# A change to a kernel

A Trainium2 kernel in raw Bass. Each change is traced through the code before it is run; then its result is given, and at the end why.

## The inputs

From the reference program:

~~~python
kernel_name = 'mk_flamingo_gated_d2_seqx_r4_4ac92a'
~~~

The reference program's inputs, by name, type and shape:

~~~text
x: float32 [8, 256, 256]
ctx_1024: float32 [8, 120, 256]
mask_Bx1xS2_bk0: bool [8, 1, 120]
mask_SxS2_fk0: float32 [256, 120]
mask_BxS2_bf0: bool [8, 120]
g_xattn: float32 [2]
g_ffn: float32 [2]
L0_xattn_Wq: float32 [256, 256]
L0_xattn_bq: float32 [256]
L0_xattn_Wk: float32 [256, 256]
L0_xattn_bk: float32 [256]
L0_xattn_Wv: float32 [256, 256]
L0_xattn_bv: float32 [256]
L0_xattn_Wo: float32 [256, 256]
L0_xattn_bo: float32 [256]
L0_ffn_Wq: float32 [16, 64, 256]
L0_ffn_Wk: float32 [16, 64, 256]
L0_ffn_Wv: float32 [8, 64, 256]
L0_ffn_Ws: float32 [16, 8, 256]
L0_ffn_Wd: float32 [16, 8, 256]
L0_ffn_Wo: float32 [8, 256, 64]
L1_xattn_W_q: float32 [256, 256]
L1_xattn_b_q: float32 [256]
L1_xattn_W_k: float32 [256, 256]
L1_xattn_b_k: float32 [256]
L1_xattn_W_v: float32 [256, 256]
L1_xattn_b_v: float32 [256]
L1_xattn_W_o: float32 [256, 256]
L1_xattn_b_o: float32 [256]
L1_ffn_Wg: float32 [256, 12]
L1_ffn_Wup: float32 [12, 256, 1024]
L1_ffn_bup: float32 [12, 1024]
L1_ffn_Wdown: float32 [12, 1024, 256]
L1_ffn_bdown: float32 [12, 256]
~~~

## The kernel

This version passes the check below. Parts that the changes do not touch are left out, as marked.

~~~python
from contextlib import ExitStack
import numpy as np
import concourse.bass as bass
from concourse import mybir
from concourse.alu_op_type import AluOpType as ALU
ACT = mybir.ActivationFunctionType
AX_X = mybir.AxisListType.X
F32 = mybir.dt.float32
F16 = mybir.dt.float16
BF16 = mybir.dt.bfloat16
I32 = mybir.dt.int32
U8 = mybir.dt.uint8
P = 128
SPLIT = 64.0
UNSPLIT = 1.0 / SPLIT ** 2
# ... lines 16 to 21 left out
B, SQ, D = 8, 256, 256
SK = 120
H = 16
DK = D // H
DH = 64
E0 = 8
E1, TOP1, HID = 12, 3, 1024
TILES = B * SQ // P
TPB = SQ // P
C = D // P
class Chain:
    def __init__(self, eng, sem, per=0, turn=0):
        self.eng, self.sem, self.base, self.per, self.n = eng, sem, turn * per, per, 0
# ... lines 35 to 37 left out
    def __call__(self, instruction):
        self.count(instruction)
        self.eng.wait_ge(self.sem, self.base + self.n)
# ... lines 41 to 44 left out
def bcast_mid(ap, n):
    return ap.unsqueeze(1).to_broadcast([ap.shape[0], n, ap.shape[1]])
def matmul3(pe, out, terms):
    last = None
# ... lines 49 to 51 left out
        last = pe.matmul(out, lhs[1], rhs[0], start=False, stop=(n == len(terms) - 1))
# ... lines 53 to 76 left out
SETUP_BANKS = 4
STRAIGHT_AFTER = 11
def setup_stage(nc, a, s):
    with ExitStack() as ctx:
        sb = lambda name, shape, dt=F32: ctx.enter_context(nc.sbuf_tensor(name, shape, dt))
        sem = lambda name: ctx.enter_context(nc.semaphore(name))
# ... lines 83 to 88 left out
        rows = sb("bias_rows", [8, P])
# ... lines 90 to 92 left out
        ps = ctx.enter_context(nc.psum_tensor("setup_psum", [P, SETUP_BANKS + 1, 512], F32))
        x_loaded = [sem(f"x_loaded{i}") for i in range(2)]
# ... lines 95 to 120 left out
        def _(sp):
            x = a["x"].rearrange("b (t p) d -> p (b t) d", p=P)
            n = TILES // 2
            for i in range(2):
                sp.dma_start(s.x[:, n * i:n * i + n, :], x[:, n * i:n * i + n, :]).then_inc(x_loaded[i], 16)
# ... lines 126 to 130 left out
        def _(act):
# ... lines 132 to 140 left out
            for g, (_, dst, _) in enumerate(groups):
                act.wait_ge(transposed, g + 1)
                act.activation(flat(dst[0]), ps[:, g % SETUP_BANKS, :], ACT.Copy, scale=SPLIT).then_inc(hi_made, 1)
                if g == STRAIGHT_AFTER:
                    act.wait_ge(w_loaded[6], 64)
                    for n in range(4):
                        act.activation(s.w0[n][:, 0], raw0[n][:], ACT.Copy, scale=SPLIT).then_inc(act_step, 1)
                    act.wait_ge(w_loaded[7], 16)
                    act.activation(s.wg[:, 0], rawwg[:], ACT.Copy, scale=SPLIT).then_inc(act_step, 1)
# ... lines 150 to 152 left out
        def _(pool):
            chain = Chain(pool, pool_step)
            chain(pool.memset(s.ident[:], 0.0))
            pool.affine_select(out=s.ident[:], in_=s.ident[:], compare_op=ALU.not_equal, fill=1.0, base=0,
                               pattern=[[-1, P]], channel_multiplier=1).then_inc(ident_made, 1)
# ... lines 158 to 164 left out
            for n, k in enumerate(("L0_xattn_bq", "L0_xattn_bk", "L1_xattn_b_q", "L1_xattn_b_k")):
                pool.dma_start(rows[2 * n:2 * n + 2, :], b2(k)).then_inc(small_loaded, 16)
# ... lines 167 to 174 left out
            pool.dma_start(s.bdown[:], a["L1_ffn_bdown"]).then_inc(small_loaded, 16)
            pool.dma_start(s.causal[:], a["mask_SxS2_fk0"].rearrange("(t p) k -> p t k", p=P)).then_inc(small_loaded, 16)
        @block.tensor
        def _(pe):
# ... lines 179 to 188 left out
            pe.transpose(ps[:, SETUP_BANKS, 8:8 + E1 * 8], rowsu[:], s.ident[0:E1 * 8, 0:E1 * 8]).then_inc(transposed, 1)
        @block.vector
        def _(dve):
# ... lines 192 to 194 left out
            for g, (_, dst, _) in enumerate(groups):
                if g < TILES:
                    if g % (TILES // 2) == 0:
                        dve.wait_ge(x_loaded[g // (TILES // 2)], 16)
# ... lines 199 to 222 left out
            for n in range(3):
                limb = bf16_part(left)
                left -= limb
                chain(dve.tensor_scalar(s.limb[:, n:n + 1], s.row_f[:], float(n), limb, ALU.is_equal, ALU.mult))
            chain(dve.tensor_reduce(s.first[:], s.limb[:], AX_X, ALU.add))
            dve.tensor_copy(s.mask_w[:, 1], s.first[:].to_broadcast([P, P]))
            dve.tensor_copy(s.ident_b[:], s.ident[:])
# ... lines 230 to 233 left out
            dve.tensor_scalar(s.tgu[:], s.tg[:], UNSPLIT, None, ALU.mult)
# ... lines 235 to 239 left out
def run_slots(eng, slot, drains):
    slot(0, 0, 0)
    slot(1, 0, 1)
    with eng.Fori(1, B // 2 - 1) as i:
        slot(2 * i, i, 0)
        slot(2 * i + 1, i, 1)
    slot(B - 2, B // 2 - 1, 0)
    slot(B - 1, B // 2 - 1, 1)
    for k in range(drains):
        slot(B + k, B // 2 + k // 2, k % 2)
# ... lines 250 to 262 left out
def xattn_stage(nc, a, s, layer):
    t = f"x{layer}_"
    w = (s.w0, s.w1)[layer]
    with ExitStack() as ctx:
        sb = lambda name, shape, dt=F32: ctx.enter_context(nc.sbuf_tensor(t + name, shape, dt))
        sem = lambda name: ctx.enter_context(nc.semaphore(t + name))
        two = lambda name, shape, dt=F32: [sb(f"{name}{i}", shape, dt) for i in range(2)]
        c_in = two("ctx", [SK, D])
        m_in = two("mask", [P, SK], U8)
        xn = two("xn", [P, TPB, D])
        xt = two("xt", [P, 2, C, SQ], F16)
        ct = two("ct", [P, 2, C, SK], F16)
        qf, kf = two("qf", [P, C, SQ]), two("kf", [P, C, SK])
        qt = two("qt", [P, 2, C, SQ], F16)
        ks = two("ks", [P, 2, C, SK], F16)
        km = two("km", [P, 2, C, 2, SK], F16)
        vf = two("vf", [SK, D])
        va = two("va", [SK, 2, H, DK + 1], F16)
        mb = two("mb", [P, SK], BF16)
        keep = two("keep", [P, SK])
        live = two("live", [P, 1])
        mx = two("mx", [P, HG])
        pr = two("pr", [P, HG, SK])
        pt = two("pt", [SK, 2, HG, P], F16)
# ... lines 287 to 289 left out
        zeros = sb("zeros", [P, WIDE])
        ps = ctx.enter_context(nc.psum_tensor(t + "ps", [P, 8, 512], F32))
        front, back = ps[:, 0, :], ps[:, 1, :]
        S = lambda u: ps[:, 2 + u % 2, 0:HG * SK].rearrange("p (h k) -> p h k", h=HG)
        PT = lambda u: ps[0:SK, 4 + u % 2, :].rearrange("p (h q) -> p h q", h=HG)
        O = lambda ti: ps[:, 6 + ti, 0:H * (DK + 1)].rearrange("p (h d) -> p h d", h=H)
# ... lines 296 to 315 left out
        rows_zeroed = sem("rows_zeroed") if layer == 1 else None
        step = sem("step")
        block = ctx.enter_context(nc.Block())
# ... lines 319 to 326 left out
        def _(sp):
            masks = (a["mask_Bx1xS2_bk0"].rearrange("b o k -> b (o k)"), a["mask_BxS2_bf0"])[layer]
            for b in range(B):
                if b >= 2:
                    sp.wait_ge(load_free, b - 1)
                sp.dma_start(c_in[b % 2][:], a["ctx_1024"][b]).then_inc(loaded[b % 2], 16)
# ... lines 333 to 339 stand in the diff
            chain = Chain(pool, ones_set)
            for par in range(2):
                chain(pool.memset(va[par][:, 0, :, DK:DK + 1], 1.0))
                chain(pool.memset(va[par][:, 1, :, DK:DK + 1], 0.0))
            chain(pool.memset(zeros[:], 0.0))
            chain(pool.memset(zeros[:, D:D + 1].bitcast(I32), TOKENS))
        @block.scalar
        def _(act):
            def evacuate(b, j):
                par = b % 2
                act.wait_ge(front_ready, XA_FRONT * b + j + 1)
                if j == XN_T:
                    ins = act.activation(xt[par][:, 0].rearrange("p c q -> p (c q)"), front, ACT.Copy, scale=SPLIT)
                elif j == CTX_T:
                    ins = act.activation(ct[par][:, 0].rearrange("p c k -> p (c k)"), front[:, 0:C * SK], ACT.Copy, scale=SPLIT)
                elif j == Q_T:
                    for to in (qf[par], qt[par][:, 0]):
                        for m in range(C):
                            ins = act.activation(to[:, m, :], front[:, m * SQ:(m + 1) * SQ], ACT.Identity,
                                                 bias=s.bqk[:, 4 * layer + m:4 * layer + m + 1], scale=UNSPLIT)
                else:
                    for m in range(C):
                        ins = act.activation(kf[par][:, m, :], front[:, m * SK:(m + 1) * SK], ACT.Identity,
                                             bias=s.bqk[:, 4 * layer + 2 + m:4 * layer + 3 + m], scale=UNSPLIT / DK ** 0.5)
                ins.then_inc(act_front, 1)
            def spread_keys(b):
                par = b % 2
                act.wait_ge(front_done, XA_FRONT_CREDIT + XA_FRONT * b + K_T + 1)
                for i in range(2):
                    ins = act.activation(km[par][:].rearrange("p l m h k -> p (l m) h k")[:, :, i, :],
                                         ks[par][:].rearrange("p l m k -> p (l m) k"), ACT.Copy, scale=s.odd_of[:, i:i + 1])
                ins.then_inc(km_ready, 1)
            def exps(b, u):
# ... lines 373 to 376 left out
                for h in range(HG):
                    ins = act.activation(pr[u % 2][:, h, :], S(u)[:, h, :], ACT.Exp, bias=mx[u % 2][:, h:h + 1])
                ins.then_inc(p_ready, 1)
            def pt_part(b, u):
# ... lines 381 to 384 left out
                act.activation(pt[u % 2][:, 0], PT(u), ACT.Copy, scale=SPLIT).then_inc(pt_hi, 1)
            def back_hi(b, ti):
                act.wait_ge(back_ready, BACK * b + 2 * ti + 1)
                act.activation(cnt[:, ti, 0], back[:, 0:D].rearrange("p (c q) -> p c q", c=C),
                               ACT.Copy).then_inc(act_back, 1)
# ... lines 390 to 407 left out
        def _(pe):
            pair = lambda ap, c, lo, n: tuple(ap[:, hl, c, lo:lo + n] for hl in range(2))
            def project(b, j):
                par = b % 2
                pe.wait_ge(front_done, XA_FRONT * b + j + 1)
                if j == XN_T:
                    pe.wait_ge(xn_ready, b + 1)
                    for c in range(C):
                        for ti in range(TPB):
                            last = pe.transpose(front[:, c * SQ + ti * P:c * SQ + (ti + 1) * P],
                                                xn[par][:, ti, c * P:(c + 1) * P], s.ident[:])
                elif j == CTX_T:
                    pe.wait_ge(loaded[par], 32 * (b // 2 + 1))
                    for c in range(C):
                        last = pe.transpose(front[:, c * SK:(c + 1) * SK], c_in[par][:, c * P:(c + 1) * P],
                                            s.ident[0:SK, 0:SK])
                elif j == V_:
                    last = matmul3(pe, front[0:SK, 0:D], [(pair(ct[par], c, 0, SK), pair(w[2], c, 0, D)) for c in range(C)])
                else:
                    wj, src, n = (w[0], xt[par], SQ) if j == Q_T else (w[1], ct[par], SK)
# ... lines 428 to 431 left out
            def score(b, u):
# ... lines 433 to 439 left out
                rows = slice(ROWS32 * r, ROWS32 * r + ROWS32)
                first = True
                if layer == 1:
                    for limb in range(3):
                        pe.matmul(S(u), s.ident_b[:], bcast_mid(s.causal_b[:, ti, limb, :], HG), start=first, stop=False)
                        first = False
                pe.matmul(S(u), s.mask_w[rows, layer, :], bcast_mid(mb[par][rows, :], HG), start=first, stop=False)
                for m in range(C):
                    for n, (ql, kl) in enumerate(((0, 0), (0, 1), (1, 0))):
                        last = pe.matmul(S(u)[:, 2 * m:2 * m + 2, :], qt[par][rows, ql, m, ti * P:ti * P + P],
# ... lines 450 to 512 left out
        def _(dve):
# ... lines 514 to 517 left out
            def normalised_x(b):
                for ti in range(TPB):
                    tile = TPB * b + ti
                    ins = dve.tensor_scalar(xn[b % 2][:, ti, :], s.x[:, tile, :], s.mv[:, tile, 0:1], s.rstd[:, tile:tile + 1],
                                            ALU.subtract, ALU.mult)
                ins.then_inc(xn_ready, 1)
# ... lines 524 to 587 left out
            def update(b, ti):
                j, tile = BACK * b + 2 * ti + 1, TPB * b + ti
                dve.wait_ge(back_ready, j + 1)
                dve.scalar_tensor_tensor(s.x[:, tile, :], back[:, 0:D], s.tgu[:, layer:layer + 1], s.x[:, tile, :],
                                         ALU.mult, ALU.add).then_inc(back_done, 1)
# ... lines 593 to 657 left out
SPREAD = 4
# ... lines 659 to 661 left out
def ffn_stage(nc, a, s):
# ... lines 663 to 668 left out
    with ExitStack() as ctx:
        sb = lambda name, shape, dt=F32: ctx.enter_context(nc.sbuf_tensor(t + name, shape, dt))
        sem = lambda name: ctx.enter_context(nc.semaphore(t + name))
        two = lambda name, shape, dt=F32: [sb(f"{name}{i}", shape, dt) for i in range(2)]
        xn = sb("xn", [P, TPB, D])
        xt = two("xt", [P, 2, C, SQ], F16)
# ... lines 675 to 701 left out
        ps = ctx.enter_context(nc.psum_tensor(t + "ps", [P, 8, 512], F32))
        bank = lambda use: ps[:, USE[use] % 2, :]
        S = lambda h: ps[:, 2 + h % 2, :].rearrange("p (t k) -> p t k", t=TPB)
# ... lines 705 to 736 left out
        def parts_of(use):
# ... lines 738 to 744 left out
            rows = v_row[:, SPREAD * r:SPREAD * r + SPREAD].rearrange("p g x c -> p (g x) c")
            return rows[:, :, 0:DH], rows[:, :, VW:VW + DH], 1.0 / SPLIT
        @block.sync
        def _(sp):
# ... lines 749 to 811 left out
            def slot(b, half, par):
                if b >= 1:
                    mask_back(b - 1, 1 - par)
                if b < B - 1:
                    values_out(b + 1)
                if b >= 1:
                    for ti in range(TPB):
                        heads_out(b - 1, ti)
                if b < B - 1:
                    values_back(b + 1)
                if b >= 1:
                    for ti in range(TPB):
                        heads_back(b - 1, ti)
                if b < B - 1:
                    mixes_out(b + 1, 1 - par)
                    mixes_back(b + 1)
                    for ti in range(TPB):
                        head_values(b + 1, 1 - par, ti)
# ... lines 830 to 832 left out
        def _(pool):
# ... lines 834 to 842 left out
            def rows(b):
# ... lines 844 to 858 left out
        def _(act):
# ... lines 860 to 866 left out
            def high(b, j):
# ... lines 868 to 871 left out
                if what == F_XN:
                    ins = act.activation(xt[b % 2][:, 0].rearrange("p c q -> p (c q)"), front, ACT.Copy, scale=SPLIT)
                elif what == F_GATES:
                    act.activation(g[:].rearrange("p a e -> p (a e)"), front, ACT.Copy, scale=UNSPLIT)
                    act.activation(mix[:], front.rearrange("p (t v h e) -> p t v h e", t=TPB, v=2, h=H)[:, :, 0],
                                   ACT.Exp, scale=-UNSPLIT).then_inc(act_high, 1)
                    return
                else:
# ... lines 880 to 884 left out
                    ins = act.activation(to, front.rearrange("p (a c) -> p a c", a=to.shape[1]), ACT.Copy, scale=scale)
                ins.then_inc(act_high, 1)
            def exps(b, h):
# ... lines 888 to 891 left out
                for ti in range(TPB):
                    ins = act.activation(pr[h % 2][:, ti, :], S(h)[:, ti, :], ACT.Exp, bias=nb[h % 2][:, ti:ti + 1])
                ins.then_inc(p_ready, 1)
            def heads_hi(b, ti):
# ... lines 896 to 898 left out
                act.activation(at_row[:, ti, :, 0:DH], at[:, ti].rearrange("p h x d -> p (h x) d"), ACT.Copy).then_inc(at_hi, 1)
            def back_hi(b, ti):
                use = b, (F_Z, ti)
                act.wait_ge(front_ready, USE[use] + 1)
                act.activation(zt[:, 0].rearrange("p c q -> p (c q)"), bank(use), ACT.Copy).then_inc(act_high, 1)
# ... lines 904 to 920 left out
        def _(pe):
            pair = lambda ap, c, lo, n: tuple(ap[:, hl, c, lo:lo + n] for hl in range(2))
            def score(b, h):
# ... lines 924 to 928 left out
                rows = slice(DH * (h % 2), DH * (h % 2) + DH)
# ... lines 930 to 1050 left out
        def _(dve):
# ... lines 1052 to 1090 left out
            def normalised_x(b):
                for ti in range(TPB):
                    tile = TPB * b + ti
                    ins = dve.tensor_scalar(xn[:, ti, :], s.x[:, tile, :], s.mv[:, tile, 0:1], s.rstd[:, tile:tile + 1],
                                            ALU.subtract, ALU.mult)
                ins.then_inc(xn_ready, 1)
# ... lines 1097 to 1146 left out
            def update(b, ti):
                use, tile = (b, (F_OUT, ti)), TPB * b + ti
                dve.wait_ge(front_ready, USE[use] + 1)
                dve.scalar_tensor_tensor(s.x[:, tile, :], bank(use)[:, 0:D], s.tgu[:, 2:3], s.x[:, tile, :],
                                         ALU.mult, ALU.add).then_inc(out_done, 1)
# ... lines 1152 to 1206 left out
BT = TPB * P
NB = (TOP1 * TILES * P + E1 * (BT - 1)) // BT
CHOICES = TOP1 * TILES
UP_PAIRS = M // 2
LAST_TURN = (NB - 4) // 2
# ... lines 1212 to 1225 stand in the diff
    with eng.Fori(1, LAST_TURN) as i:
        slot(2 * i + 1, 1, i)
        slot(2 * i + 2, 0, i + 1)
    for j in range(2 * LAST_TURN + 1, NB):
        slot(j, j % 2, j // 2)
def moe_stage(nc, a, s, out):
    t = "m_"
    rows_in = s.rows_in
    with ExitStack() as ctx:
        sb = lambda name, shape, dt=F32: ctx.enter_context(nc.sbuf_tensor(t + name, shape, dt))
# ... lines 1236 to 1255 stand in the diff
        self.uraw, self.draw, self.us, self.dsp, self.bue = uraw, draw, us, dsp, bue
        self.u_loaded = [sem(f"u_loaded{i}") for i in range(2)]
        self.d_loaded = [sem(f"d_loaded{i}") for i in range(2)]
        self.up_hi, self.up_split = sem("up_hi"), sem("up_split")
        self.down_hi, self.down_split = sem("down_hi"), sem("down_split")
        self.u_ready, self.y_ready = sem("u_ready"), sem("y_ready")
    def load_up(self, sp, j, par, turn=0, first=False):
        e = sp.value_load(self.expert_of[0:1, bass.ds(j, 1)], min_val=0, max_val=E1 - 1)
        if not first:
            sp.wait_ge(self.up_split, j + 1)
        sp.dma_start(self.uraw[par][:],
                     self.a["L1_ffn_Wup"][bass.ds(e, 1)].rearrange("o (c p) h -> (o p) c h", p=P)).then_inc(self.u_loaded[par], 16)
    def load_down(self, sp, j, par, turn=0, first=False):
        e = sp.value_load(self.expert_of[0:1, bass.ds(j, 1)], min_val=0, max_val=E1 - 1)
        if not first:
            sp.wait_ge(self.down_split, j + 1)
        sp.dma_start(self.draw[par][:],
                     self.a["L1_ffn_Wdown"][bass.ds(e, 1)].rearrange("o (m p) d -> (o p) m d", p=P)).then_inc(self.d_loaded[par], 16)
    def split_up_hi(self, act, j, par, turn, first=False):
        act.wait_ge(self.u_loaded[par], 16 * (turn + 1))
        if not first:
            act.wait_ge(self.u_ready, UP_PAIRS * (j + 1))
        act.activation(self.us[par][:, 0], self.uraw[par][:], ACT.Copy, scale=SPLIT).then_inc(self.up_hi, 1)
    def split_down_hi(self, act, j, par, turn, first=False):
        act.wait_ge(self.d_loaded[par], 16 * (turn + 1))
        if not first:
            act.wait_ge(self.y_ready, TPB * (j + 1))
        act.activation(self.dsp[par][:, 0], self.draw[par][:], ACT.Copy, scale=SPLIT).then_inc(self.down_hi, 1)
    def split_up_lo(self, dve, j, par, turn=0):
        e = dve.value_load(self.expert_of[0:1, bass.ds(j, 1)], min_val=0, max_val=E1 - 1)
        dve.tensor_copy(self.bue[par][:].unsqueeze(1), self.s.bup[:, bass.ds(e, 1), :])
        dve.wait_ge(self.up_hi, j + 1)
        dve.scalar_tensor_tensor(self.us[par][:, 1], self.uraw[par][:], SPLIT, self.us[par][:, 0],
                                 ALU.mult, ALU.subtract).then_inc(self.up_split, 1)
    def split_down_lo(self, dve, j, par, turn=0):
# ... lines 1291 to 1297 stand in the diff
        sem("cw_exp"), sem("cwt_ready"), sem("cwt_done"), sem("b_ready"), sem("b_done"))
    dve_step = sem("dve_step")
    cw_ready, shifted = sem("cw_ready"), sem("shifted")
# ... lines 1301 to 1309 stand in the diff
        token = sb("token", [P, TILES], I32)
        g, work, hit = (sb(n, [P, TILES, E1]) for n in ("g", "work", "hit"))
        chosen = sb("chosen", [P, TOP1, TILES, E1])
        picked = sb("picked", [P, TOP1, TILES, E1])
        sel, cw = sb("sel", [P, TILES, E1]), sb("cw", [P, TILES, E1])
        cw_out = xn[:, :, D + 1:D + META]
        sel16 = sb("sel16", [P, TILES, E1], F16)
        before, ones = sb("before", [P, P], F16), sb("ones", [P, P], F16)
        place = sb("place", [P, TILES, E1])
# ... lines 1319 to 1325 stand in the diff
        tr = lambda k: ps[:, k % 2, :]
# ... lines 1327 to 1351 stand in the diff
            for j in range(2):
                weights.load_down(sp, j, j, first=True)
            sp.wait_ge(b_done, TILES)
            sp.dma_start(out.rearrange("b (t p) d -> p (b t) d", p=P), s.x[:]).then_inc(out_based, 16)
            sp.wait_ge(out_based, 16)
        @block.scalar
        def _(act):
            for k in range(B):
                act.wait_ge(tr_ready, k + 1)
                if k >= 2:
                    act.wait_ge(gate_done, k - 1)
                act.activation(xt[k % 2][:, 0], tr(k).rearrange("p (c q) -> p c q", c=C),
                               ACT.Copy, scale=SPLIT).then_inc(tr_hi, 1)
            act.wait_ge(shifted, 1)
# ... lines 1366 to 1372 stand in the diff
        @block.tensor
        def _(pe):
            def gate(k):
                pe.wait_ge(tr_done, k + 1)
                for ti in range(TPB):
                    last = matmul3(pe, G[:, TPB * k + ti, :],
                                   [(tuple(xt[k % 2][:, hl, c, ti * P:(ti + 1) * P] for hl in range(2)),
                                     tuple(s.wg[:, hl, c, :] for hl in range(2))) for c in range(C)])
                last.then_inc(gate_done, 1)
            for k in range(B):
# ... lines 1383 to 1385 left out
                for c in range(C):
                    for ti in range(TPB):
                        last = pe.transpose(tr(k)[:, c * SQ + ti * P:c * SQ + (ti + 1) * P],
                                            xn[:, TPB * k + ti, c * P:(c + 1) * P], s.ident[:])
                last.then_inc(tr_ready, 1)
# ... lines 1391 to 1397 stand in the diff
                pe.matmul(RANK[:, tile + 1:, :], ones[:], bcast_mid(sel16[:, tile, :], TILES - 1 - tile),
                          start=False, stop=(tile == TILES - 2))
            for tile in range(TILES):
# ... lines 1401 to 1417 stand in the diff
            dve.scalar_tensor_tensor(xt[k % 2][:, 1], tr(k).rearrange("p (c q) -> p c q", c=C),
                                     SPLIT, xt[k % 2][:, 0], ALU.mult, ALU.subtract).then_inc(tr_done, 1)
        @block.vector
        def _(dve):
            chain = Chain(dve, dve_step)
            dve.sem_inc(weights.up_split, 2)
            dve.sem_inc(weights.down_split, 2)
            for k in range(B):
                for ti in range(TPB):
                    tile = TPB * k + ti
                    ins = dve.tensor_scalar(xn[:, tile, 0:D], s.x[:, tile, :], s.mv[:, tile, 0:1],
                                            s.rstd[:, tile:tile + 1], ALU.subtract, ALU.mult)
                ins.then_inc(xn_ready, 1)
# ... lines 1431 to 1434 left out
            chain(dve.tensor_scalar(g[:], G, UNSPLIT, None, ALU.mult))
            src = g[:]
            for r in range(TOP1):
                most = top[:, min(r, 1), :]
                chain(dve.tensor_reduce(most, src, AX_X, ALU.max))
                chain(dve.tensor_tensor(hit[:], src, bcast(most, E1), ALU.is_equal))
                chain(dve.tensor_tensor(hit[:], hit[:], bcast_mid(s.rank[:], TILES), ALU.mult))
                chain(dve.tensor_reduce(top[:, 2, :], hit[:], AX_X, ALU.max))
                chain(dve.tensor_tensor(chosen[:, r], hit[:], bcast(top[:, 2, :], E1), ALU.is_equal))
                if r < TOP1 - 1:
                    chain(dve.scalar_tensor_tensor(work[:], chosen[:, r], MASKED, src, ALU.mult, ALU.add))
                    src = work[:]
            chain(dve.tensor_tensor(sel[:], chosen[:, 0], chosen[:, 1], ALU.add))
# ... lines 1448 to 1454 stand in the diff
            chain(dve.tensor_tensor(cw[:], work[:], sel[:], ALU.mult))
            chain(dve.tensor_reduce(top[:, 1, :], cw[:], AX_X, ALU.add))
            chain(dve.reciprocal(top[:, 2, :], top[:, 1, :]))
            chain(dve.tensor_scalar(top[:, 2, :], top[:, 2, :], s.tg[:, 3:4], None, ALU.mult))
            dve.tensor_tensor(cw_out, cw[:], bcast(top[:, 2, :], E1), ALU.mult).then_inc(cw_ready, 1)
            dve.wait_ge(counted, 1)
            chain(dve.tensor_scalar(filled[:], TOTAL, float(BT - 1), None, ALU.add))
            chain(dve.tensor_scalar(filled[:], filled[:], BT.bit_length() - 1, None, ALU.logical_shift_right))
            chain(dve.tensor_copy(blocks[:], filled[:]))
            chain(dve.tensor_copy(ends[:, 0:1], blocks[:, 0:1]))
            for e in range(1, E1):
                chain(dve.tensor_tensor(ends[:, e:e + 1], ends[:, e - 1:e], blocks[:, e:e + 1], ALU.add))
            chain(dve.tensor_tensor(start[:], ends[:], blocks[:], ALU.subtract))
            chain(dve.scalar_tensor_tensor(place[:], bcast_mid(start[:], TILES), float(BT), RANK, ALU.mult, ALU.add))
# ... lines 1469 to 1495 stand in the diff
    xt_hi, xt_split = sem("xt_hi"), sem("xt_split")
    u_ready = sem("u_ready")
    h_gelu = sem("h_gelu")
    h_hi, h_done = sem("h_hi"), sem("h_done")
    y_ready = sem("y_ready")
    y_done = sem("y_done")
    block = ctx.enter_context(nc.Block())
    U = lambda q: ps[:, q, :].rearrange("p (m k) -> p m k", m=2)
    T = ps[:, UP_PAIRS, :]
    Y = lambda ti: ps[:, UP_PAIRS + 1 + ti, 0:D]
    def ahead(j, par, turn, n, do):
        if not isinstance(j, int) or j + n < NB:
            do(j + n, (par + n) % 2, turn + (par + n) // 2)
    @block.sync
# ... lines 1510 to 1530 stand in the diff
    def _(pool):
# ... lines 1532 to 1542 stand in the diff
            pool.wait_ge(y_added[par], 32 * ((NB + 1 - par) // 2))
    @block.scalar
    def _(act):
        act.sem_inc(h_gelu, UP_PAIRS)
        up_part = lambda j, par, turn: weights.split_up_hi(act, j, par, turn)
        down_part = lambda j, par, turn: weights.split_down_hi(act, j, par, turn)
        def rows_part(j, par, turn):
            act.wait_ge(turned, 2 + j + 1)
            act.activation(xt[par][:, 0].rearrange("p c q -> p (c q)"), T, ACT.Copy, scale=SPLIT).then_inc(xt_hi, 1)
        def gelus(j, par, turn):
            for q in range(UP_PAIRS):
                act.wait_ge(u_ready, UP_PAIRS * (j + 2) + q + 1)
                act.wait_ge(h_done, UP_PAIRS * j + q + 1)
                for m in range(2):
                    ins = act.activation(hf[:, q, m, :], U(q)[:, m, :], ACT.Gelu, bias=weights.bue[par][:, 2 * q + m:2 * q + m + 1],
                                         scale=UNSPLIT)
                ins.then_inc(h_gelu, 1)
# ... lines 1560 to 1562 left out
        def slot(j, par, turn):
            ahead(j, par, turn, 2, up_part)
            ahead(j, par, turn, 1, gelus)
            ahead(j, par, turn, 2, rows_part)
            ahead(j, par, turn, 1, down_part)
        run_blocks(act, slot)
    @block.tensor
    def _(pe):
        pe.sem_inc(u_ready, 2 * UP_PAIRS)
# ... lines 1572 to 1583 stand in the diff
            pe.wait_ge(xt_split, 1 + j + 1)
            for q in range(UP_PAIRS):
                pe.wait_ge(h_gelu, UP_PAIRS * j + q + 1)
                for m in (2 * q, 2 * q + 1):
                    last = matmul3(pe, U(q)[:, m % 2, :],
                                   [(tuple(weights.us[par][:, hl, k, m * P:(m + 1) * P] for hl in range(2)),
                                     tuple(xt[par][:, hl, k, :] for hl in range(2))) for k in range(C)])
                last.then_inc(u_ready, 1)
        def down(j, par, turn):
            pe.wait_ge(h_done, UP_PAIRS * (j + 2))
            pe.wait_ge(down_split, 2 + j + 1)
            for ti in range(TPB):
                pe.wait_ge(y_done, TPB * j + ti + 1)
                matmul3(pe, Y(ti),
                        [(tuple(hs[par][:, hl, m, ti * P:(ti + 1) * P] for hl in range(2)),
                          tuple(weights.dsp[par][:, hl, m, :] for hl in range(2))) for m in range(M)]).then_inc(y_ready, 1)
        turn_rows(0, 0, 0)
        turn_rows(1, 1, 0)
        up(0, 0, 0)
        def slot(j, par, turn):
# ... lines 1604 to 1610 stand in the diff
        dve.sem_inc(h_done, UP_PAIRS)
        dve.sem_inc(y_done, TPB)
        up_part = lambda j, par, turn: weights.split_up_lo(dve, j, par)
        down_part = lambda j, par, turn: weights.split_down_lo(dve, j, par)
        def rows_part(j, par, turn):
            dve.wait_ge(xt_hi, j + 1)
            dve.scalar_tensor_tensor(xt[par][:, 1].rearrange("p c q -> p (c q)"), T, SPLIT,
                                     xt[par][:, 0].rearrange("p c q -> p (c q)"),
                                     ALU.mult, ALU.subtract).then_inc(xt_split, 1)
        def hidden(j, par, turn):
            for q in range(UP_PAIRS):
                n = UP_PAIRS * j + q
                dve.wait_ge(h_gelu, UP_PAIRS + n + 1)
                if q == 0:
                    dve.wait_ge(y_ready, TPB * (j + 1))
                dve.tensor_scalar(hs[par][:, 0, 2 * q:2 * q + 2, :], hf[:, q], SPLIT, None, ALU.mult).then_inc(h_hi, 1)
                dve.wait_ge(h_hi, n + 1)
                dve.scalar_tensor_tensor(hs[par][:, 1, 2 * q:2 * q + 2, :], hf[:, q], SPLIT, hs[par][:, 0, 2 * q:2 * q + 2, :],
# ... lines 1629 to 1644 stand in the diff
            ahead(j, j % 2, j // 2, 2, up_part)
            ahead(j, j % 2, j // 2, 1, hidden)
            ahead(j, j % 2, j // 2, 2, rows_part)
            ahead(j, j % 2, j // 2, 1, down_part)
        output(NB - 1)
OUTPUTS = {"out": ((B, SQ, D), F32)}
def build(nc, a, out):
    s = Store()
    with ExitStack() as ctx:
        sb = lambda name, shape, dt=F32: ctx.enter_context(nc.sbuf_tensor(name, shape, dt))
        s.x = sb("x", [P, TILES, D])
# ... lines 1656 to 1661 left out
        s.wg = sb("wg", [P, 2, C, E1], F16)
        s.ident = sb("ident", [P, P])
        s.head_of = sb("head_of", [P, 8])
        s.odd_of = sb("odd_of", [P, 2])
        s.row, s.row_f, s.first, s.limb = sb("row", [P, 1], I32), sb("row_f", [P, 1]), sb("first", [P, 1]), sb("limb", [P, 3])
        s.e16 = sb("e16", [P, P], F16)
        s.mask_w = sb("mask_w", [P, 2, P], BF16)
        s.ident_b = sb("ident_b", [P, P], BF16)
        s.causal_b = sb("causal_b", [P, TPB, 3, SK], BF16)
# ... lines 1671 to 1677 stand in the diff
        s.bdown = sb("bdown", [E1, D])
        s.causal = sb("causal", [P, TPB, SK])
        s.tg, s.tgu = sb("tg", [P, 4]), sb("tgu", [P, 4])
        s.mv, s.mvs, s.bn = sb("mv", [P, TILES, 2]), sb("mvs", [P, 2]), sb("bn", [P, 6])
        s.xs = sb("xs", [P, D])
        s.var, s.nt, s.rstd = sb("var", [P, TILES]), sb("nt", [P, TILES]), sb("rstd", [P, TILES])
# ... lines 1684 to 1693 left out
def store_stage(nc, a, s, out):
    with ExitStack() as ctx:
        done = ctx.enter_context(nc.semaphore("out_stored"))
        block = ctx.enter_context(nc.Block())
# ... lines 1698 to 1708 left out
def kernel(**inputs):
# ... lines 1710 to 1715 left out
    for name in _INS:
        v = _np.ascontiguousarray(inputs[name])
        arrays[f"in_{name}"] = v
        drams[name] = nc.dram_tensor(f"in_{name}", v.shape, _mybir.dt.from_np(v.dtype), kind="ExternalInput").ap()
    out = nc.dram_tensor("out_0", (B, SQ, D), F32, kind="ExternalOutput").ap()
# ... lines 1721 to 1723 left out
~~~

## The check

Each version is built for the chip and then run in the instruction-level simulator with its race detector on. The run must end, and the outputs must be finite and agree with the reference within bounds. A version can fail by a data race, a semaphore race, a deadlock, NaN or inf, wrong values, a read of memory that it has not written, or a refusal by the build. The simulator fills memory that was never written with NaN and refuses most reads of bytes that still belong to an earlier tile.

## Change 1, to the kernel above

~~~diff
--- before.py
+++ after.py
@@ -333,7 +333,7 @@
                 sp.dma_start(m_in[b % 2][:], masks[b:b + 1, :].partition_broadcast(P)).then_inc(loaded[b % 2], 16)
             if layer == 1:
                 sp.wait_ge(ones_set, 6)
-                sp.dma_start(s.rows_in.rearrange("(n p) d -> p n d", p=P), bcast_mid(zeros[:], NB * TPB)).then_inc(rows_zeroed, 16)
+                sp.dma_start(s.rows_in[0:1, :], zeros[0:1, :]).then_inc(rows_zeroed, 16)
                 sp.wait_ge(rows_zeroed, 16)
         @block.gpsimd
         def _(pool):
@@ -1212,14 +1212,18 @@
 TOKENS = TILES * P
 META = 1 + E1
 WIDE = 272
-RING = 8
+RING = 6
+AHEAD = 3
+COLUMNS = NB * TPB
+HOT_GROUP = 8
 ROUTE_SEMS = ("xn_ready", "tr_ready", "tr_hi", "tr_done", "gate_done", "cw_exp", "cwt_ready",
               "cwt_done", "b_ready", "b_done", "dve_step", "cw_ready", "shifted", "masks_made",
-              "sel_ready", "counted", "slots_ready", "experts_ready", "sent", "out_based")
+              "sel_ready", "counted", "experts_ready", "hot_ready", "map_ready", "map_done",
+              "table_written", "out_based")
 EXPERT_SEMS = ("up_hi", "up_split", "down_hi", "down_split", "turned", "xt_hi", "xt_split", "u_ready",
                "h_gelu", "h_hi", "h_done", "y_ready", "y_done")
-LOAD_SEMS = (*(f"{n}{i}" for n in ("u_loaded", "d_loaded", "x_loaded", "y_added") for i in range(2)),
-             *(f"meta_loaded{i}" for i in range(RING)))
+LOAD_SEMS = (*(f"{n}{i}" for n in ("u_loaded", "d_loaded", "y_added") for i in range(2)),
+             *(f"x_loaded{i}" for i in range(RING)))
 def run_blocks(eng, slot):
     for j in range(3):
         slot(j, j % 2, j // 2)
@@ -1236,20 +1240,25 @@
         sems = {name: ctx.enter_context(nc.semaphore(t + name))
                 for name in (*ROUTE_SEMS, *EXPERT_SEMS, *LOAD_SEMS)}
         sem = lambda name: sems[name]
-        slot_of = sb("slot_of", [P, CHOICES], I32)
+        row_of = sb("row_of", [P, COLUMNS], I32)
         expert_of = sb("expert_of", [1, NB], I32)
         with ExitStack() as work:
             buf = lambda name, shape, dt=F32: work.enter_context(nc.sbuf_tensor(t + name, shape, dt))
             two = lambda name, shape, dt=F32: [buf(f"{name}{i}", shape, dt) for i in range(2)]
             uraw, draw = two("uraw", [P, C, HID]), two("draw", [P, M, D])
             us, dsp = two("us", [P, 2, C, HID], F16), two("ds", [P, 2, M, D], F16)
-            xg = two("xg", [P, TPB, D])
+            xg = [buf(f"xg{i}", [P, TPB, WIDE]) for i in range(RING)]
             xt = two("xt", [P, 2, C, BT], F16)
             ps = work.enter_context(nc.psum_tensor(t + "ps", [P, 8, 512], F32))
             bue = two("bue", [P, M])
             weights = ExpertWeights(a, s, sem, uraw, draw, us, dsp, bue, expert_of)
-            route(nc, s, t, sem, ps, xt, rows_in, slot_of, expert_of, weights, out)
-            run_experts(nc, s, t, sem, work, ps, xg, xt, rows_in, out, weights)
+            route(nc, s, t, sem, ps, xt, xg, rows_in, row_of, expert_of, weights, out)
+            run_experts(nc, s, t, sem, work, ps, xg, xt, rows_in, row_of, out, weights)
+def gather_rows(pool, j, sem, xg, rows_in, row_of):
+    for ti in range(TPB):
+        column = j * TPB + ti
+        pool.indirect_dma_start(xg[j % RING][:, ti, :], None, rows_in[:, :],
+                                bass.IndirectOffsetOnAxis(row_of[:, column:column + 1], 0)).then_inc(sem(f"x_loaded{j % RING}"), 16)
 class ExpertWeights:
     def __init__(self, a, s, sem, uraw, draw, us, dsp, bue, expert_of):
         self.a, self.s, self.expert_of = a, s, expert_of
@@ -1291,7 +1300,7 @@
         dve.wait_ge(self.down_hi, j + 1)
         dve.scalar_tensor_tensor(self.dsp[par][:, 1], self.draw[par][:], SPLIT, self.dsp[par][:, 0],
                                  ALU.mult, ALU.subtract).then_inc(self.down_split, 1)
-def route(nc, s, t, sem, ps, xt, rows_in, slot_of, expert_of, weights, out):
+def route(nc, s, t, sem, ps, xt, xg, rows_in, row_of, expert_of, weights, out):
     xn_ready, tr_ready, tr_hi, tr_done = sem("xn_ready"), sem("tr_ready"), sem("tr_hi"), sem("tr_done")
     gate_done = sem("gate_done")
     cw_exp, cwt_ready, cwt_done, b_ready, b_done = (
@@ -1301,9 +1310,9 @@
     masks_made = sem("masks_made")
     sel_ready = sem("sel_ready")
     counted = sem("counted")
-    slots_ready = sem("slots_ready")
     experts_ready = sem("experts_ready")
-    sent, out_based = sem("sent"), sem("out_based")
+    hot_ready, map_ready, map_done = sem("hot_ready"), sem("map_ready"), sem("map_done")
+    table_written, out_based = sem("table_written"), sem("out_based")
     with ExitStack() as prep:
         sb = lambda name, shape, dt=F32: prep.enter_context(nc.sbuf_tensor(t + name, shape, dt))
         xn = sb("xn", [P, TILES, WIDE])
@@ -1319,7 +1328,14 @@
         top = sb("top", [P, 3, TILES])
         filled, blocks, ends = sb("filled", [P, E1], I32), sb("blocks", [P, E1]), sb("ends", [P, E1])
         start = sb("start", [P, E1])
-        slot_f = sb("slot_f", [P, CHOICES])
+        slot_f, slot_i = sb("slot_f", [P, CHOICES]), sb("slot_i", [P, CHOICES], I32)
+        lane_i, column_i = sb("lane_i", [P, CHOICES], I32), sb("column_i", [P, CHOICES], I32)
+        lane_f, column_f = sb("lane_f", [P, CHOICES]), sb("column_f", [P, CHOICES])
+        lanes_i, lanes = sb("lanes_i", [P, P], I32), sb("lanes", [P, P], F16)
+        row_i, row_f = sb("row_i", [P, TILES], I32), sb("row_f", [P, TILES])
+        lane_hot = sb("lane_hot", [P, CHOICES, P], F16)
+        column_hot = weights.dsp[1][:].rearrange("p l m d -> p (l m d)")[:, 0:CHOICES * COLUMNS].rearrange(
+            "p (n k) -> p n k", n=CHOICES)
         nth, nth_f = sb("nth", [1, NB], I32), sb("nth_f", [1, NB])
         past, expert_f = sb("past", [1, NB, E1]), sb("expert_f", [1, NB])
         cwt = sb("cwt", [E1, TILES * P])
@@ -1327,25 +1343,32 @@
         G = ps[:, 2, 0:TILES * E1].rearrange("p (t e) -> p t e", t=TILES)
         RANK = ps[:, 3, 0:TILES * E1].rearrange("p (t e) -> p t e", t=TILES)
         TOTAL = ps[:, 4, 0:E1]
+        CW_T = lambda q: ps[0:E1, 5 + q % 2, :]
+        MAP = ps[:, 7, 0:COLUMNS]
+        BASE = lambda tile: ps[:, tile % 2, 0:D]
         block = prep.enter_context(nc.Block())
         @block.gpsimd
         def _(pool):
             chain = Chain(pool, masks_made)
             pool.memset(ones[:], 1.0)
             chain(pool.memset(before[:], 1.0))
+            chain(pool.iota(row_i[:], [[P, TILES]], base=1, channel_multiplier=1))
+            chain(pool.iota(lanes_i[:], [[1, P]], base=0, channel_multiplier=0))
+            pool.tensor_copy(row_f[:], row_i[:])
+            chain(pool.tensor_copy(lanes[:], lanes_i[:]))
             pool.iota(nth[:], [[1, NB]], base=0, channel_multiplier=0)
             pool.memset(xn[:, :, D + META:WIDE], 0.0)
             pool.iota(token[:], [[P, TILES]], base=0, channel_multiplier=1)
             pool.affine_select(out=before[:], in_=before[:], compare_op=ALU.is_ge, fill=0.0, base=-1,
                                pattern=[[1, P]], channel_multiplier=-1).then_inc(masks_made, 1)
-            pool.wait_ge(slots_ready, 1)
-            pool.wait_ge(cw_ready, 1)
-            for n in range(CHOICES):
-                pool.indirect_dma_start(rows_in[:, :], bass.IndirectOffsetOnAxis(slot_of[:, n:n + 1], 0),
-                                        xn[:, n % TILES, :], None).then_inc(sent, 16)
-            pool.wait_ge(sent, 16 * CHOICES)
+            pool.wait_ge(table_written, 16)
+            pool.wait_ge(map_done, 1)
+            for j in range(AHEAD):
+                gather_rows(pool, j, sem, xg, rows_in, row_of)
         @block.sync
         def _(sp):
+            sp.wait_ge(cw_ready, 1)
+            sp.dma_start(rows_in[1:1 + TOKENS, :].rearrange("(t p) d -> p t d", p=P), xn[:]).then_inc(table_written, 16)
             sp.wait_ge(experts_ready, 1)
             for j in range(2):
                 weights.load_up(sp, j, j, first=True)
@@ -1366,7 +1389,7 @@
             act.activation(work[:], work[:], ACT.Exp).then_inc(cw_exp, 1)
             for q in range(TILES // 4):
                 act.wait_ge(cwt_ready, q + 1)
-                act.activation(cwt[:, q * 512:(q + 1) * 512], ps[0:E1, 4 + q, :], ACT.Copy).then_inc(cwt_done, 1)
+                act.activation(cwt[:, q * 512:(q + 1) * 512], CW_T(q), ACT.Copy).then_inc(cwt_done, 1)
             weights.split_up_hi(act, 0, 0, 0, first=True)
             weights.split_up_hi(act, 1, 1, 0, first=True)
             weights.split_down_hi(act, 0, 0, 0, first=True)
@@ -1391,7 +1414,7 @@
                 if k >= 1:
                     gate(k - 1)
             gate(B - 1)
-            pe.wait_ge(masks_made, 2)
+            pe.wait_ge(masks_made, 5)
             pe.wait_ge(sel_ready, 1)
             pe.matmul(RANK, before[:], sel16[:], start=True, stop=False)
             for tile in range(TILES - 1):
@@ -1401,17 +1424,23 @@
                 last = pe.matmul(TOTAL, ones[:], sel16[:, tile, :], start=(tile == 0), stop=(tile == TILES - 1))
             last.then_inc(counted, 1)
             pe.wait_ge(cw_ready, 1)
-            pe.wait_ge(slots_ready, 1)
             for q in range(TILES // 4):
+                if q >= 2:
+                    pe.wait_ge(cwt_done, q - 1)
                 for ti in range(4):
-                    last = pe.transpose(ps[0:E1, 4 + q, ti * P:(ti + 1) * P], cw_out[:, 4 * q + ti, :], s.ident[:])
+                    last = pe.transpose(CW_T(q)[:, ti * P:(ti + 1) * P], cw_out[:, 4 * q + ti, :], s.ident[:])
                 last.then_inc(cwt_ready, 1)
+            for n in range(CHOICES):
+                if n % HOT_GROUP == 0:
+                    pe.wait_ge(hot_ready, n // HOT_GROUP + 1)
+                last = pe.matmul(MAP, lane_hot[:, n, :], column_hot[:, n, :], start=(n == 0), stop=(n == CHOICES - 1))
+            last.then_inc(map_ready, 1)
             for tile in range(TILES):
                 if tile % 4 == 0:
                     pe.wait_ge(cwt_done, tile // 4 + 1)
                 if tile >= 2:
                     pe.wait_ge(b_done, tile - 1)
-                pe.matmul(ps[:, 2 + tile % 2, 0:D], cwt[:, tile * P:(tile + 1) * P], s.bdown[:],
+                pe.matmul(BASE(tile), cwt[:, tile * P:(tile + 1) * P], s.bdown[:],
                           start=True, stop=True).then_inc(b_ready, 1)
         def lo_part(dve, k):
             dve.wait_ge(tr_hi, k + 1)
@@ -1448,7 +1477,7 @@
             chain(dve.tensor_tensor(sel[:], sel[:], chosen[:, 2], ALU.add))
             dve.tensor_copy(sel16[:], sel[:]).then_inc(sel_ready, 1)
             dve.tensor_tensor(work[:], g[:], bcast(top[:, 0, :], E1), ALU.subtract).then_inc(shifted, 1)
-            dve.wait_ge(masks_made, 2)
+            dve.wait_ge(masks_made, 5)
             dve.tensor_copy(nth_f[:], nth[:])
             dve.tensor_copy(xn[:, :, D].bitcast(I32), token[:])
             dve.wait_ge(cw_exp, 1)
@@ -1469,27 +1498,35 @@
             for r in range(TOP1):
                 chain(dve.tensor_tensor(picked[:, r], chosen[:, r], place[:], ALU.mult))
             chain(dve.tensor_reduce(slot_f[:], picked[:].rearrange("p r t e -> p (r t) e"), AX_X, ALU.add))
-            dve.tensor_copy(slot_of[:], slot_f[:]).then_inc(slots_ready, 1)
+            chain(dve.tensor_copy(slot_i[:], slot_f[:]))
+            dve.tensor_scalar(lane_i[:], slot_i[:], P - 1, None, ALU.bitwise_and)
+            chain(dve.tensor_scalar(column_i[:], slot_i[:], P.bit_length() - 1, None, ALU.logical_shift_right))
+            dve.tensor_copy(lane_f[:], lane_i[:])
+            chain(dve.tensor_copy(column_f[:], column_i[:]))
             chain(dve.tensor_tensor(past[:], bcast(nth_f[:], E1), bcast_mid(ends[0:1, :], NB), ALU.is_ge))
             chain(dve.tensor_reduce(expert_f[:], past[:], AX_X, ALU.add))
             dve.tensor_scalar(expert_of[:], expert_f[:], float(E1 - 1), None, ALU.min).then_inc(experts_ready, 1)
+            for n in range(CHOICES):
+                dve.tensor_scalar(lane_hot[:, n, :], lanes[:], lane_f[:, n:n + 1], None, ALU.is_equal)
+                ins = dve.tensor_scalar(column_hot[:, n, :], lanes[:, 0:COLUMNS], column_f[:, n:n + 1],
+                                        row_f[:, n % TILES:n % TILES + 1], ALU.is_equal, ALU.mult)
+                if n % HOT_GROUP == HOT_GROUP - 1:
+                    ins.then_inc(hot_ready, 1)
+            dve.wait_ge(map_ready, 1)
+            dve.tensor_copy(row_of[:], MAP).then_inc(map_done, 1)
             dve.wait_ge(experts_ready, 1)
+            weights.split_up_lo(dve, 0, 0)
             for tile in range(TILES):
                 dve.wait_ge(b_ready, tile + 1)
-                dve.tensor_tensor(s.x[:, tile, :], s.x[:, tile, :], ps[:, 2 + tile % 2, 0:D], ALU.add).then_inc(b_done, 1)
-            dve.wait_ge(b_done, TILES)
-            weights.split_up_lo(dve, 0, 0)
-            weights.split_up_lo(dve, 1, 1)
-            weights.split_down_lo(dve, 0, 0)
-def run_experts(nc, s, t, sem, ctx, ps, xg, xt, rows_in, out, weights):
+                dve.tensor_tensor(s.x[:, tile, :], s.x[:, tile, :], BASE(tile), ALU.add).then_inc(b_done, 1)
+def run_experts(nc, s, t, sem, ctx, ps, xg, xt, rows_in, row_of, out, weights):
     sb = lambda name, shape, dt=F32: ctx.enter_context(nc.sbuf_tensor(t + name, shape, dt))
     two = lambda name, shape, dt=F32: [sb(f"{name}{i}", shape, dt) for i in range(2)]
     hf = sb("hf", [P, UP_PAIRS, 2, BT])
     hs = two("hs", [P, 2, M, BT], F16)
     yo = two("yo", [P, TPB, D])
-    meta = [sb(f"meta{i}", [P, TPB, META]) for i in range(RING)]
-    x_loaded, y_added = ([sem(f"{n}{i}") for i in range(2)] for n in ("x_loaded", "y_added"))
-    meta_loaded = [sem(f"meta_loaded{i}") for i in range(RING)]
+    x_loaded = [sem(f"x_loaded{i}") for i in range(RING)]
+    y_added = [sem(f"y_added{i}") for i in range(2)]
     out_based = sem("out_based")
     up_split, down_split = weights.up_split, weights.down_split
     turned = sem("turned")
@@ -1510,21 +1547,10 @@
     def _(sp):
         load_up = lambda j, par, turn: weights.load_up(sp, j, par)
         load_down = lambda j, par, turn: weights.load_down(sp, j, par)
-        def load_rows(j):
-            rows = rows_in[j * BT:(j + 1) * BT, :].rearrange("(t p) d -> p t d", p=P)
-            if j >= 2:
-                sp.wait_ge(turned, 2 + j - 1)
-            sp.dma_start(xg[j % 2][:], rows[:, :, 0:D]).then_inc(x_loaded[j % 2], 16)
-            if j >= RING:
-                sp.wait_ge(y_added[j % 2], 32 * ((j - RING) // 2 + 1))
-            sp.dma_start(meta[j % RING][:], rows[:, :, D:D + META]).then_inc(meta_loaded[j % RING], 16)
-        for j in range(3):
-            load_rows(j)
         load_up(2, 0, 1)
         for j in range(NB):
             if j + 3 < NB:
                 load_up(j + 3, (j + 3) % 2, 0)
-                load_rows(j + 3)
             if j + 2 < NB:
                 load_down(j + 2, j % 2, 0)
     @block.gpsimd
@@ -1532,11 +1558,13 @@
         rows_of = out.rearrange("b s d -> (b s) d")
         pool.wait_ge(out_based, 16)
         for j in range(NB):
+            if j + AHEAD < NB:
+                gather_rows(pool, j + AHEAD, sem, xg, rows_in, row_of)
             pool.wait_ge(y_done, TPB * (j + 2))
             if j >= 1:
                 pool.wait_ge(y_added[1 - j % 2], 32 * ((j + 1) // 2))
             for ti in range(TPB):
-                pool.indirect_dma_start(rows_of, bass.IndirectOffsetOnAxis(meta[j % RING][:, ti, 0:1].bitcast(I32), 0),
+                pool.indirect_dma_start(rows_of, bass.IndirectOffsetOnAxis(xg[j % RING][:, ti, D:D + 1].bitcast(I32), 0),
                                         yo[j % 2][:, ti, :], None, bounds_check=TOKENS - 1, oob_is_err=False,
                                         compute_op=ALU.add).then_inc(y_added[j % 2], 16)
         for par in range(2):
@@ -1572,12 +1600,12 @@
         pe.sem_inc(y_ready, 2 * TPB)
         pe.sem_inc(turned, 2)
         def turn_rows(j, par, turn):
-            pe.wait_ge(x_loaded[par], 16 * (turn + 1))
+            pe.wait_ge(x_loaded[j % RING], 16 * TPB * (j // RING + 1))
             pe.wait_ge(xt_split, j + 1)
             for c in range(C):
                 for ti in range(TPB):
                     last = pe.transpose(T[:, c * BT + ti * P:c * BT + (ti + 1) * P],
-                                        xg[par][:, ti, c * P:(c + 1) * P], s.ident[:])
+                                        xg[j % RING][:, ti, c * P:(c + 1) * P], s.ident[:])
             last.then_inc(turned, 1)
         def up(j, par, turn):
             pe.wait_ge(up_split, 2 + j + 1)
@@ -1604,7 +1632,8 @@
             ahead(j, par, turn, 1, up)
             ahead(j, par, turn, 2, turn_rows)
             down(j, par, turn)
-        run_blocks(pe, slot)
+        for j in range(NB):
+            slot(j, j % 2, j // 2)
     @block.vector
     def _(dve):
         dve.sem_inc(xt_split, 1)
@@ -1629,16 +1658,18 @@
                                          ALU.mult, ALU.subtract).then_inc(h_done, 1)
         def output(j):
             e = dve.value_load(weights.expert_of[0:1, j:j + 1], min_val=0, max_val=E1 - 1)
-            dve.wait_ge(meta_loaded[j % RING], 16 * (j // RING + 1))
+            dve.wait_ge(x_loaded[j % RING], 16 * TPB * (j // RING + 1))
             if j >= 2:
                 dve.wait_ge(y_added[j % 2], 32 * (j // 2))
             for ti in range(TPB):
                 dve.wait_ge(y_ready, TPB * (j + 2) + ti + 1)
-                dve.tensor_scalar(yo[j % 2][:, ti, :], Y(ti), meta[j % RING][:, ti, bass.ds(e + 1, 1)], UNSPLIT,
+                dve.tensor_scalar(yo[j % 2][:, ti, :], Y(ti), xg[j % RING][:, ti, bass.ds(e + D + 1, 1)], UNSPLIT,
                                   ALU.mult, ALU.mult).then_inc(y_done, 1)
         rows_part(0, 0, 0)
         rows_part(1, 1, 0)
+        up_part(1, 1, 0)
         hidden(0, 0, 0)
+        down_part(0, 0, 0)
         for j in range(NB):
             if j >= 1:
                 output(j - 1)
@@ -1671,7 +1702,7 @@
         s.bo16 = sb("bo16", [P, 2, 2, D], F16)
         s.stage_step = ctx.enter_context(nc.semaphore("stage_step"))
         s.rank = sb("rank", [P, E1])
-        s.rows_in = nc.dram_tensor("expert_in", (NB * BT, WIDE), F32).ap()
+        s.rows_in = nc.dram_tensor("expert_in", (1 + TOKENS, WIDE), F32).ap()
         s.bqk = sb("bqk", [P, 8])
         s.bup = sb("bup", [P, E1, HID // P])
         s.bv, s.bo = sb("bv", [P, 2, D]), sb("bo", [P, 2, D])
~~~

### Trace

**Step 1. The hunks.**
- xattn sync: the zeroing DMA now writes only `rows_in[0:1, :]`.
- Constants: RING 8 to 6; AHEAD 3, COLUMNS, HOT_GROUP; semaphore names changed.
- `moe_stage`: `row_of` replaces `slot_of`; `xg` becomes six [P, 2, 272] tiles; `gather_rows` added.
- `route` tiles: lane, column and row tiles, `lane_hot`, and `column_hot` over `dsp[1]`. PSUM: CW_T banks 5/6, MAP 7, BASE 0/1.
- `route` pool: two iotas and two copies; gathers replace the scatters. Sync: one DMA writes the table.
- `route` act and PE: CW_T reuse, MAP matmuls, BASE; masks_made 2 to 5. DVE: splits slots, builds hot tiles, copies MAP, drops two up/down splits.
- `run_experts`: meta and row loads removed, gathers and offsets from `xg`, PE loop unrolled, DVE does `up_part(1)` and `down_part(0)`.
- `build`: `rows_in` has 2049 rows.

**Step 2. Sizes.** NB = (6144 + 3060)//256 = 35, so COLUMNS = 70 and CHOICES = 48. `column_hot` takes 48·70 = 3360 of the 4096 fp16 elements in `dsp[1]`. MAP takes 280 bytes of a 2 KiB bank. The semaphore names count 22 + 13 + 12 = 47.

SBUF: `xg` grows from 4096 to 13056 bytes and the prep tiles grow by about 14 KiB, of which `lane_hot` is 12288. The store's weight tiles are left out, so the total cannot be formed. The visible MoE part is about 81 KiB shared plus 51 KiB prep, which leaves room for `s` in the usable 208 KiB the Trainium skill gives on its SBUF page. Some risk stays.

**Step 3. masks_made.** Increments: before memset 1, row_i iota 2, lanes_i iota 3, lanes copy 4, affine_select 5. Both `wait_ge(masks_made, 5)` match. Are the iotas visible to the copies? `row_f` reads `row_i` after the wait for 2, and `lanes` reads `lanes_i` after the wait for 3. The uncounted `row_f`, `ones`, `nth`, token and xn pad writes precede affine_select on each Pool core, whose completion needs all eight.

**Step 4. Slot arithmetic.** Slot = 128·column + lane. `bitwise_and` with 127 and a shift by 7 act on int32 `slot_i`, which is chained first. The `lane_i` write is older on the same queue than the chained `column_i`, so both exist before the copies; `lane_f` likewise precedes the chained `column_f`. Block j, half ti, lane p is slot 256j + 128ti + p, hence column 2j + ti: `column = j * TPB + ti` agrees. The largest column is 69, covered by `lanes[:, 0:COLUMNS]`.

**Step 5. Precision of the map.** `row_i` is 128·tile + p + 1, from 1 to 2048. Does fp16 hold them? Integers to 2048 are exact, and the top value is exactly 2048. `row_f[:, n % TILES]` fits choice n = r·16 + tile, from "p (r t) e". Each slot has at most one contributor, since `before` is one only for i > p and so RANK is exclusive. fp32 accumulation is exact, and an empty slot gives 0.

**Step 6. Row 0.** It comes from `zeros[0:1, :]` with TOKENS at column D, after `ones_set` 6, and sync waits `rows_zeroed` 16. A gathered row 0 yields token 2048, above bounds_check 2047 with `oob_is_err=False`, so it is dropped; its features are zero, not NaN. Rows 1 to 2048 come from `xn` in (t p) order, the order of row_i.

**Step 7. The table DMA.** Sync waits only cw_ready. Who wrote all 272 columns? D features: DVE. Column D: DVE token copy. 257..268: cw_out, whose instruction raises cw_ready. 269..271: Pool, before masks_made 5, which DVE awaited. PE reading `cw_out` concurrently is a read. Pool awaits `table_written` 16 before gathering, so `xn` may die afterwards.

**Step 8. PSUM in route.** TOTAL is bank 4 and RANK bank 3, both read by DVE while PE writes 5 and 6. Losing the `slots_ready` wait is therefore harmless: CW_T no longer shares bank 4 and BASE no longer uses 2/3. CW_T(2) waits cwt_done 1 and CW_T(3) waits 2. BASE banks 0/1 last held tr(6), tr(7); `gate(7)` waited tr_done 8, and lo_part follows act's tr_hi. BASE(tile) for tile 2 waits b_done 1. MAP is one group alone in bank 7, started at n = 0; DVE reads it after map_ready, raised by the last matmul.

**Step 9. hot tiles.** DVE increments hot_ready at n = 7, 15, ..., 47, six times; PE waits 1..6 at n = 0, 8, ..., 40. Is `dsp[1]` written elsewhere in route? Act's shown down split takes j = 0, so it uses `dsp[0]`; `load_down(1)` fills `draw[1]`, a different tile. The first writer of `dsp[1]` is down_part(1) in the next block.

**Step 10. Route deadlock.** DVE raises cw_ready, experts_ready and six hot_ready with no wait on PE after `counted`. Act empties CW_T before its weight splits, so PE reaches MAP, and DVE's map_ready wait ends. `split_up_lo(0)` then needs up_hi 1, fed by sync after cw_ready and experts_ready. BASE needs cwt_done 4, already given. Sync awaits b_done 16 before reading s.x.

**Step 11. Moved splits.** up_split: preset 2, route makes 3. `up_part(1)` makes 4 before hidden(0). PE up(0) needs 3; up(1) needs 4. load_up(2) needs 3, load_up(3) needs 4. load_down(2) needs down_split 3, made by down_part(0) after hidden(0). hidden(0) needs gelus(0), which needs only up(0) and `bue[0]`; PE down(0) waits 3. No cycle forms. In slot 0, DVE goes on to up_part(2), whose act half needs u_ready 12 = 8 + 4, met by up(0). `bue[0]` is rewritten only after hidden(0) saw gelus(0).

**Step 12. The gather ring.** y_done after output(j) is 2(j + 2), exactly Pool's wait. At trip j Pool gathers j + 3 into slot (j + 3)%6, last used by block j − 3. Trip j − 1 waited for output(j − 1), so PE's transposes and DVE's meta read of j − 3 are done. Did the scatter of j − 3 finish reading its offsets? Trip j − 2 waited for y_added of block j − 3. First reuse: j = 3 gathers block 6 into slot 0, with block 0's scatter awaited in trip 1. Last: j = 31 gathers 34 into slot 4, last used by 28.

**Step 13. x_loaded counts.** Each block adds 2·16; waits are 32·(j//6 + 1): 32 for block 0, 96 for block 17, 192 for 34. Could block j + 6's increments meet block j's wait? Its gathers issue only after output(j + 2), after both waiters passed. The first gathers are issued in route and awaited in `run_experts`, and `xg`, `row_of` and DRAM outlive route. Scatter offsets are read after y_done, behind DVE's x_loaded wait.

**Step 14. PE loop and progress.** `x_loaded[j % RING]` needs a Python j, and PE now loops in Python. turn_rows(j + 2) in slot j needs gather j + 2, issued at trip j − 1, after output(j − 2). DVE reaches that output without slot j. The column `e + D + 1` runs 257 to 268, below 272.

**Step 15. Weighing.** No fault was found. The riskiest new access is the gather into a reused `xg` slot while an earlier scatter may still read offsets there; `pool.wait_ge(y_added[1 - j % 2], 32 * ((j + 1) // 2))` together with the y_done wait closes it. What remains is SBUF room, not computable from the printed lines, and left-out lines. The forecast is a pass.

Verdict before the run: it passes the check (chance of passing: 84 in 100).

### Result

The version passed the check. It also gave the right result on a Trainium2 chip.

## Why change 1 passed

A near version failed with a data race:

~~~text
RaceCondition: Single-core race (core 0)
READ(m_row_i) without proper synchronization with prior op WRITE(m_row_i) which is Pool instruction #97, but this READ is only synchronized with Pool instructions through #96.
Prior Instruction I-18509 :  PL Iota out=[dt.int32@m_row_i_set:[[16, 128], [1, 16]]] pattern=[[128, 16]] base=1 channel_multiplier=1 
Current Instruction I-18512 :  PL TensorCopy wait:S[m_masks_made]>=2 out=[dt.float32@m_row_f_set:[[16, 128], [1, 16]]] in=[dt.int32@m_row_i_set:[[16, 128], [1, 16]]] 
~~~

From that version to this one:

~~~diff
--- before.py
+++ after.py
@@ -1353,4 +1353,8 @@
             pool.memset(ones[:], 1.0)
             chain(pool.memset(before[:], 1.0))
+            chain(pool.iota(row_i[:], [[P, TILES]], base=1, channel_multiplier=1))
+            chain(pool.iota(lanes_i[:], [[1, P]], base=0, channel_multiplier=0))
+            pool.tensor_copy(row_f[:], row_i[:])
+            chain(pool.tensor_copy(lanes[:], lanes_i[:]))
             pool.iota(nth[:], [[1, NB]], base=0, channel_multiplier=0)
             pool.memset(xn[:, :, D + META:WIDE], 0.0)
@@ -1358,8 +1362,4 @@
             pool.affine_select(out=before[:], in_=before[:], compare_op=ALU.is_ge, fill=0.0, base=-1,
                                pattern=[[1, P]], channel_multiplier=-1).then_inc(masks_made, 1)
-            pool.iota(row_i[:], [[P, TILES]], base=1, channel_multiplier=1)
-            chain(pool.iota(lanes_i[:], [[1, P]], base=0, channel_multiplier=0))
-            pool.tensor_copy(row_f[:], row_i[:])
-            chain(pool.tensor_copy(lanes[:], lanes_i[:]))
             pool.wait_ge(table_written, 16)
             pool.wait_ge(map_done, 1)
@@ -1415,5 +1415,5 @@
                     gate(k - 1)
             gate(B - 1)
-            pe.wait_ge(masks_made, 2)
+            pe.wait_ge(masks_made, 5)
             pe.wait_ge(sel_ready, 1)
             pe.matmul(RANK, before[:], sel16[:], start=True, stop=False)
@@ -1478,5 +1478,5 @@
             dve.tensor_copy(sel16[:], sel[:]).then_inc(sel_ready, 1)
             dve.tensor_tensor(work[:], g[:], bcast(top[:, 0, :], E1), ALU.subtract).then_inc(shifted, 1)
-            dve.wait_ge(masks_made, 4)
+            dve.wait_ge(masks_made, 5)
             dve.tensor_copy(nth_f[:], nth[:])
             dve.tensor_copy(xn[:, :, D].bitcast(I32), token[:])
~~~

The easiest place to break was the `Chain` over `masks_made`. A chain waits for the number of increments it has counted itself, but `affine_select` raises the same semaphore with a plain `then_inc` that the chain does not count.

In the near version `affine_select` stood before the new iotas. The chained memset of `before` made 1 and `affine_select` made 2, so the wait after `chain(pool.iota(lanes_i[:], ...))`, also for 2, could be met with neither iota done. The message shows this: the copy into `m_row_f_set` carries `wait:S[m_masks_made]>=2`, is synchronized through #96 only, and reads what Iota #97 writes.

In the passing version the four new lines stand before `affine_select`, and the `row_i` iota is itself chained. The increments are memset 1, `row_i` 2, `lanes_i` 3, `lanes` copy 4, `affine_select` 5. The uncounted increment comes last, so each chain wait covers its own producer: 2 for `row_i`, 3 for `lanes_i`.

The deciding rule comes from the code and the message: a wait orders a read only if its value cannot be reached without the producer. The Trainium skill's GPSIMD page says that consecutive Pool instructions are not a barrier between Q7 cores.

The trace in hindsight. The forecast was right. Step 3 decided it: it recounted 1 to 5 and placed `row_f` after the wait for 2 and `lanes` after the wait for 3. It did not name the hazard of an uncounted increment earlier in the chain, and step 15 ranked the gather ring as riskier.

The recount gives 47 semaphores, 13056 bytes for `xg`, waits of 32, 96 and 192 for blocks 0, 17 and 34, and block 34 in slot 4 after block 28.

Step 10 relied on left-out lines for DVE's wait before it reads G, and step 11 on left-out lines for who calls `gelus(0)`. Step 2 left the SBUF total open; the successful build settles it. The chip run also gave the right result.

To carry over. When chained instructions are added to a Pool stream whose semaphore is also raised by an instruction outside the chain, recount every increment in issue order and check that no chain wait can be met without its own producer.
